# Regrouped DRAM layout of the one-hot count tables (`a_tab`, `gw_tab`), with matching padding fills, gather loops, load path and `sweep` splitting

A Trainium2 kernel in raw Bass, reviewed for correctness before it was run.

## The reference

~~~python
import numpy as np
import jax
import jax.numpy as jnp
def _softmax(x, axis=-1):
    return jax.nn.softmax(x, axis=axis)
def _gelu(x):
    return jax.nn.gelu(x, approximate=True)
def _silu(x):
    return jax.nn.silu(x)
def _sigmoid(x):
    return jax.nn.sigmoid(x)
def _layernorm(x, axis=-1, eps=1e-05):
    m = jnp.mean(x, axis=axis, keepdims=True)
    v = jnp.var(x, axis=axis, keepdims=True)
    return (x - m) / jnp.sqrt(v + eps)
def _scatter_add(tgt, idx, src, axis=0):
    return tgt.at[idx].add(src)
def _segment_sum(src, seg, n):
    return jax.ops.segment_sum(src, seg, n)
kernel_name = 'mk_gnn_preln_d2_gnn_r8_5e7029'
def setup_inputs(seed: int=0):
    np.random.seed(seed)
    _w = jnp.asarray
    def _rec_inputs():
        import jax
        import jax.numpy as jnp
        _gk = jax.random.key(seed)
        x = -0.0001006 + 1 * jax.random.normal(jax.random.fold_in(_gk, 1), (12500, 48), jnp.float32)
        src = jax.random.randint(jax.random.fold_in(_gk, 2), (400000,), 0, 12500, jnp.int32)
        dst = jax.random.randint(jax.random.fold_in(_gk, 3), (400000,), 0, 12500, jnp.int32)
        _o = jnp.argsort(dst, stable=True)
        src = src[_o]
        dst = dst[_o]
        edge_attr_16 = 0.000196303 + 1.00016 * jax.random.normal(jax.random.fold_in(_gk, 11), (400000, 16), jnp.float32)
        return (x, src, dst, edge_attr_16)
    x, src, dst, edge_attr_16 = _rec_inputs()
    def _L0_gnn_setup():
        import jax, jax.numpy as jnp
        import numpy as np
        N_NODES = 12500
        N_EDGES = 200000
        IN_F = 48
        OUT_F = 48
        key = jax.random.key(seed)
        k1, k2, k3, k4 = jax.random.split(key, 4)
        x = jax.random.normal(k1, (N_NODES, IN_F), dtype=jnp.float32)
        edge_index = jax.random.randint(k2, (2, N_EDGES), 0, N_NODES, dtype=jnp.int32)
        bound = 1.0 / np.sqrt(IN_F)
        W = jax.random.uniform(k3, (OUT_F, IN_F), minval=-bound, maxval=bound, dtype=jnp.float32)
        b = jax.random.uniform(k4, (OUT_F,), minval=-bound, maxval=bound, dtype=jnp.float32)
        return {'x': x, 'edge_index': edge_index, 'W': W, 'b': b}
    _L0_gnn_all = _L0_gnn_setup()
    _L0_gnn_in = {k: v for k, v in _L0_gnn_all.items() if k in ('W', 'b')}
    del _L0_gnn_all
    def _L1_gnn_setup():
        import jax, jax.numpy as jnp
        import numpy as np
        N_NODES = 12500
        N_EDGES = 200000
        N_FEAT = 48
        N_EDGE_FEAT = 16
        HIDDEN = 128
        key = jax.random.key(seed)
        ks = jax.random.split(key, 8)
        tot = 2 * N_FEAT + N_EDGE_FEAT
        s1 = 1.0 / np.sqrt(tot)
        s2 = 1.0 / np.sqrt(HIDDEN)
        return {'x': jax.random.normal(ks[0], (N_NODES, N_FEAT), dtype=jnp.float32), 'edge_index': jax.random.randint(ks[1], (2, N_EDGES), 0, N_NODES, dtype=jnp.int64), 'edge_feat': jax.random.normal(ks[2], (N_EDGES, N_EDGE_FEAT), dtype=jnp.float32), 'W1': jax.random.normal(ks[3], (tot, HIDDEN), dtype=jnp.float32) * s1, 'b1': jnp.zeros((HIDDEN,), dtype=jnp.float32), 'W2': jax.random.normal(ks[4], (HIDDEN, HIDDEN), dtype=jnp.float32) * s2, 'b2': jnp.zeros((HIDDEN,), dtype=jnp.float32), 'W3': jax.random.normal(ks[5], (HIDDEN, N_FEAT), dtype=jnp.float32) * s2, 'b3': jnp.zeros((N_FEAT,), dtype=jnp.float32)}
    _L1_gnn_all = _L1_gnn_setup()
    _L1_gnn_in = {k: v for k, v in _L1_gnn_all.items() if k in ('W1', 'b1', 'W2', 'b2', 'W3', 'b3')}
    del _L1_gnn_all
    return {'x': x, 'src': src, 'dst': dst, 'edge_attr_16': edge_attr_16, 'L0_gnn_W': _L0_gnn_in['W'], 'L0_gnn_b': _L0_gnn_in['b'], 'L1_gnn_W1': _L1_gnn_in['W1'], 'L1_gnn_b1': _L1_gnn_in['b1'], 'L1_gnn_W2': _L1_gnn_in['W2'], 'L1_gnn_b2': _L1_gnn_in['b2'], 'L1_gnn_W3': _L1_gnn_in['W3'], 'L1_gnn_b3': _L1_gnn_in['b3']}
def reference(x, src, dst, edge_attr_16, L0_gnn_W, L0_gnn_b, L1_gnn_W1, L1_gnn_b1, L1_gnn_W2, L1_gnn_b2, L1_gnn_W3, L1_gnn_b3):
    import jax
    import jax.numpy as jnp
    def _L0_gnn_ref(x, edge_index, W, b):
        import jax, jax.numpy as jnp
        import numpy as np
        N_NODES = 12500
        N_EDGES = 200000
        IN_F = 48
        OUT_F = 48
        row, col = (edge_index[0], edge_index[1])
        n = x.shape[0]
        deg = jnp.bincount(row, length=n).astype(x.dtype)
        deg_inv_sqrt = jnp.where(deg > 0, jax.lax.rsqrt(jnp.where(deg > 0, deg, 1.0)), 0.0)
        norm = deg_inv_sqrt[row] * deg_inv_sqrt[col]
        msg = norm[:, None] * x[col]
        agg = jax.ops.segment_sum(msg, row, num_segments=n)
        out = agg @ W.T + b
        return jax.nn.relu(out)
    def _L1_gnn_ref(x, edge_index, edge_feat, W1, b1, W2, b2, W3, b3):
        import jax, jax.numpy as jnp
        import numpy as np
        N_NODES = 12500
        N_EDGES = 200000
        N_FEAT = 48
        N_EDGE_FEAT = 16
        HIDDEN = 128
        source = edge_index[0]
        target = edge_index[1]
        edge = jnp.concatenate([x[source], x[target], edge_feat], axis=-1)
        h = jax.nn.relu(edge @ W1 + b1)
        h = jax.nn.relu(h @ W2 + b2)
        message = h @ W3 + b3
        n = x.shape[0]
        msum = jax.ops.segment_sum(message, target, num_segments=n)
        cnt = jax.ops.segment_sum(jnp.ones((target.shape[0],), dtype=x.dtype), target, num_segments=n)
        update = msum / jnp.maximum(cnt, 1.0)[:, None]
        return x + update
    edge_index = jnp.stack([src, dst])
    h = jnp.maximum(_layernorm(x, axis=-1), 0.0)
    x = x + _L0_gnn_ref(h, edge_index, L0_gnn_W, L0_gnn_b)
    h = jnp.maximum(_layernorm(x, axis=-1), 0.0)
    x = x + _L1_gnn_ref(h, edge_index, edge_attr_16, L1_gnn_W1, L1_gnn_b1, L1_gnn_W2, L1_gnn_b2, L1_gnn_W3, L1_gnn_b3)
    return x
_drawn_inputs = setup_inputs
def setup_inputs(seed=0):
    import zlib
    import numpy as np
    out = dict(_drawn_inputs(seed))
    spreads = {'L1_gnn_b1': (0.0, 0.338), 'L1_gnn_b2': (0.0, 0.1), 'L1_gnn_b3': (0.0, 0.1)}
    factors = {'edge_attr_16': 3.114}
    for name, (base, spread) in spreads.items():
        noise = np.random.default_rng([zlib.crc32(name.encode()), seed]).standard_normal(out[name].shape)
        drawn = base * np.exp(spread * noise) if base else spread * noise
        out[name] = jnp.asarray(drawn.astype(out[name].dtype))
    for name, factor in factors.items():
        out[name] = (out[name] * factor).astype(out[name].dtype)
    return out
~~~

## The kernel before

This version passed the check below.

Parts that the change does not touch are left out, as marked.

~~~python
from contextlib import ExitStack
import concourse.bass as bass
from concourse import mybir
P = 128
GROUP = 4
UNROLL = 4
DEPTH = 8
PLANES = 3
SPAN = 32
WIN_TILES = 2
WIN = 11
FOLD = 11
SEG = 1152
ROUND = 12
CHUNK = SEG // 3
READ = 4
PAD_NODE = 1 << 20
EPS = 1e-5
ALU = mybir.AluOpType
ACT = mybir.ActivationFunctionType
AX = mybir.AxisListType
F32 = mybir.dt.float32
# ... lines 23 to 25 left out
def divisor(n, most):
    return max(d for d in range(1, most + 1) if n % d == 0)
def paced(eng, steps, body, unroll=UNROLL):
    for s in range(unroll):
        body(s, s)
    with eng.Fori(1, steps // unroll - 1) as r:
        for s in range(unroll):
            body(eng.snap(r * unroll + s), s)
    for s in range(unroll):
        body(steps - unroll + s, s)
def wait_past(eng, sem, value):
    if not isinstance(value, int) or value > 0:
        eng.wait_ge(sem, value)
def lagged(eng, steps, lag, body):
    head = lag + lag % 2
    pairs = max(0, steps - head) // 2
    for k in range(head):
        body(k, k % 2)
    if pairs:
        with eng.Fori(head // 2, head // 2 + pairs) as r:
            for s in range(2):
                body(eng.snap(r * 2 + s), s)
    for k in range(head + 2 * pairs, steps + lag):
        body(k, k % 2)
def sweep(eng, windows, lag, body):
    units = -(-windows // (ROUND * FOLD)) * FOLD
    half = units // 2
    def built(r):
        return max(0, min(ROUND, windows - r * ROUND))
    def like(r):
        return built(r), r // half
    body(0, None, None, built(0), 0, 0)
    if lag > 1:
        with eng.Fori(1, lag) as r:
            body(r, None, None, ROUND, 0, 0)
    for sb in range(units // FOLD):
        u = sb * FOLD
        lo = 0
        while lo < FOLD:
            hi = lo + 1
            while 0 < lo and hi < FOLD and like(u + hi + lag) == like(u + lo + lag):
                hi += 1
            n, home = like(u + lo + lag)
            if hi - lo == 1:
                body(u + lo + lag, u + lo, lo, n, sb, home)
            else:
                with eng.Fori(lo, hi) as k:
                    body(eng.snap(k + (u + lag)), eng.snap(k + u), k, n, sb, home)
            lo = hi
def in_slot(q, slot, slots, per):
    return (q - slot) * (per // slots) + (slot // slots + 1) * per
def build_gnn(nc, x, src_col, dst_col, dst_row, edge_t, w0_t, b0, w1ab, w1c, b1, w2, b2, w3, b3, out):
    N, F = out.shape
    NB = x.shape[0] // P
    NP = NB * P
    NPP = NP + P
    TP = src_col.shape[1]
    NG = TP // GROUP
    W = GROUP * P
    WH = W // 2
    EF = edge_t.shape[0]
    H = w2.shape[0]
    CB = divisor(NB, 7)
    NK = NB // CB
    HG = divisor(NG, 7)
    CHUNKS = NG // HG
    PARTS = [(NB * n // 4, NB * (n + 1) // 4) for n in range(4)]
    SCANS = (NG - 1).bit_length()
    GP = divisor(NG, P)
    GK = NG // GP
    NW = TP // WIN_TILES
    WK = GK * GROUP // WIN_TILES
    WE = WIN_TILES * P
    ROWS = WIN * FOLD
    BLKS = SEG // P
    OUT_F = PLANES * F
    NS = -(-NW // (ROUND * FOLD))
    NWP = NS * ROUND * FOLD
    LAG = FOLD + 2
    assert FOLD * SEG >= NP and ROWS <= P and NW % 2 == 0 and NW >= LAG * ROUND and BLKS == 9
    assert NG % UNROLL == 0 and NG % DEPTH == 0 and NG >= 3 * DEPTH and H == P
    def dram(name, shape, dt):
        return nc.dram_tensor(name, shape, dt).ap()
    sum_tab = dram("sum_tab", [NPP, F], F32)
    a_tab = [dram(f"a_tab{k}", [NWP // 2 // READ, ROWS, READ, SEG], BF16) for k in range(2)]
    gw_tab = dram("gw_tab", [NWP * WIN, OUT_F], BF16)
    g_tab = dram("g_tab", [NPP, PLANES * F], BF16)
    p_tab = dram("p_tab", [NPP, H], F32)
    q_tab = dram("q_tab", [NPP, PLANES * H], BF16)
    ext_tab = dram("ext_tab", [2, NW], F32)
    cnt_tab = dram("cnt_tab", [1, NP], F32)
    rel_row = dram("rel_row", [NG, W], BF16)
    def node_view(table):
        return table[0:NP, :].rearrange("(b p) f -> p b f", p=P)
    with ExitStack() as whole:
        def sb(name, shape, dt, ctx=whole):
            return ctx.enter_context(nc.sbuf_tensor(name, shape, dt))
        def ps(name, shape, dt, ctx):
            return ctx.enter_context(nc.psum_tensor(name, shape, dt))
        def sem(name, ctx=whole):
            return ctx.enter_context(nc.semaphore(name))
        any_turn = sem("any_turn")
        dst_rel = sb("dst_rel", [P, TP], F32)
        x1 = sb("x1", [P, NB, F], F32)
        big = sb("big", [P, max(FOLD * BLKS * OUT_F, NPP)], F32)
        sched = sb("sched", [1, 3, NG], I32)
        extra_total = sb("extra_total", [1, 1], I32)
# ... lines 133 to 153 left out
        seg_acc = big[:, 0:NPP]
        def linker(eng, chain):
            count = [0]
            def link(ins):
                count[0] += 1
                ins.then_inc(chain, 1)
                eng.wait_ge(chain, count[0])
            return link
        def center(dve, link, a, out_a, squares, st):
# ... lines 163 to 168 left out
            link(dve.tensor_scalar(st, st, 1.0 / F, EPS, ALU.mult, ALU.add))
        def load_base(eng, q):
            return eng.value_load(sched[0:1, 0, bass.ds(q, 1)], min_val=0, max_val=N - 1)
        def each_extra(eng, offset, body):
            total = eng.value_load(extra_total[0:1, 0:1], min_val=0, max_val=NB * NG)
            with eng.If(total > 0):
                with eng.Fori(0, NG) as q:
                    extra = eng.value_load(sched[0:1, 1, bass.ds(q, 1)], min_val=0, max_val=NB)
                    with eng.If(extra > 0):
                        before = eng.value_load(sched[0:1, 2, bass.ds(q, 1)], min_val=0, max_val=NB * NG)
                        base = load_base(eng, q)
                        with eng.Fori(0, extra) as x:
                            first = eng.snap(nc.s_assert_within(base + (x * P + offset), 0, NP))
                            body(eng.snap(before + x), q, first, x)
        def one_hots(dve, hot, dst, values=None):
            values = iota_b if values is None else values
            return dve.tensor_tensor(hot[:, :, :], values[:, :].unsqueeze(1).to_broadcast([P, GROUP, P]),
# ... lines 186 to 194 left out
        with ExitStack() as ctx:
# ... lines 196 to 203 left out
            NF = NB * F
# ... lines 205 to 234 left out
            rel_saved = sem("rel_saved", ctx)
            ext_saved = sem("ext_saved", ctx)
            ext_loaded = sem("ext_loaded", ctx)
            zero_ready = sem("zero_ready", ctx)
            zeroed = sem("zeroed", ctx)
            g_ready = sem("g_ready", ctx)
            g_saved = sem("g_saved", ctx)
            ids_copied = sem("ids_copied", ctx)
            digits_ready = sem("digits_ready", ctx)
            digits_copied = sem("digits_copied", ctx)
            pow_ask = sem("pow_ask", ctx)
            pow_done = sem("pow_done", ctx)
            act_ready = sem("act_ready", ctx)
            chain = sem("chain", ctx)
            pool_chain = sem("pool_chain", ctx)
            PADS = 2
            ZEROS = 3 + PADS
            assert WIN == FOLD and ((NWP - NW) * ROWS * SEG // P) % PADS == 0
            assert (NWP - NW) * ROWS * SEG // P // PADS <= 2 * NF and 0 < NWP - NW < READ * FOLD and NW % READ == 0 and NWP % (2 * READ) == 0
            block = ctx.enter_context(nc.Block())
            @block.sync
            def _(sp):
                sp.dma_start(row_view, dst_row.rearrange("(p k) (two e) -> p (k two) e", k=GK, two=2)).then_inc(row_loaded, 16)
                sp.dma_start(src_i[:, :], src_col).then_inc(loaded, 16)
                sp.dma_start(dst_i[:, :], dst_col).then_inc(loaded, 16)
                sp.dma_start(x1[:, :, :], x.rearrange("(b p) f -> p b f", p=P)).then_inc(x_loaded, 16)
                sp.wait_ge(ext_ready, 1)
                for k in range(2):
                    sp.dma_start(ext_tab[k:k + 1, :].rearrange("o (p k) -> p (o k)", k=WK),
                                 ext[:, k, :]).then_inc(ext_saved, 16)
                sp.wait_ge(ext_saved, 32)
                sp.wait_ge(digits_copied, 1)
                sp.dma_start(ext_bc, ext_tab.unsqueeze(0).to_broadcast([P, 2, NW])).then_inc(ext_loaded, 16)
                sp.wait_ge(rel_ready, 1)
                sp.dma_start(rel_row.rearrange("(p k) e -> p k e", k=GK), rel_b).then_inc(rel_saved, 16)
                sp.wait_ge(const_ready, 1)
                sp.dma_start(g_tab[NP:NPP, :], zero_b[:, 0:PLANES * F]).then_inc(g_saved, 16)
                sp.dma_start(q_tab[NP:NPP, :], zero_b[:, :]).then_inc(g_saved, 16)
                sp.dma_start(p_tab[NP:NPP, :], zero_b[:, 0:2 * H].bitcast(F32)).then_inc(g_saved, 16)
                for n, (a, z) in enumerate(PARTS):
                    sp.wait_ge(g_ready, n + 1)
                    sp.dma_start(node_view(g_tab)[:, a:z, :], g_planes[:, a:z, :]).then_inc(g_saved, 16)
                sp.wait_ge(rel_saved, 16)
                sp.wait_ge(g_saved, 48 + 16 * len(PARTS))
            @block.scalar
            def _(act):
                act.wait_ge(loaded, 32)
                act.copy(key_r[:, :], src_i[:, :])
                act.copy(dst_rel[:, :], dst_i[:, :]).then_inc(ids_copied, 1)
                act.wait_ge(digits_ready, 1)
                act.copy(lo_b[:, :], dst_i[:, :])
                act.copy(hi_b[:, :], src_i[:, :]).then_inc(digits_copied, 1)
                act.wait_ge(zero_ready, 1)
                act.wait_ge(ext_loaded, 16)
                act.dma_start(node_view(sum_tab), scratch).then_inc(zeroed, 16)
                act.dma_start(sum_tab[NP:NPP, :], scratch[:, 0, :]).then_inc(zeroed, 16)
                pad = a_tab[1][(NW - NWP // 2) // READ:NWP // 2 // READ, :, :, :].rearrange("q r w e -> (q r w e)")
                width = (NWP - NW) * ROWS * SEG // P
                for k in range(PADS):
                    act.dma_start(pad.rearrange("(p e) -> p e", p=P)[:, k * (width // PADS):(k + 1) * (width // PADS)],
                                  zeros[:, 0:width // PADS]).then_inc(zeroed, 16)
                last = gw_tab[(NWP - READ * FOLD) * WIN:NWP * WIN, :].rearrange("(w r) f -> w r f", w=READ)
                blank = (NWP - NW) // READ * WIN
                act.dma_start(last[:, ROWS - blank:ROWS, :].rearrange("w r f -> w (r f)"),
                              zeros[0:READ, 0:blank * OUT_F]).then_inc(zeroed, 16)
                act.wait_ge(pow_done, 1)
                for b in range(NB):
                    last = act.activation(act_in[:, b, :], act_in[:, b, :], ACT.Relu, scale=stat[:, b:b + 1])
                last.then_inc(act_ready, 1)
                act.wait_ge(zeroed, ZEROS * 16)
            @block.gpsimd
            def _(pool):
                link = linker(pool, pool_chain)
                pool.memset(big[:, 0:NF], 0.0).then_inc(zero_ready, 1)
                def iota(dst, steps, base, by_partition):
                    return pool.iota(dst, steps, base=base, channel_multiplier=by_partition,
                                     allow_small_or_imprecise_dtypes=True)
                iota(iota_b[:, :], [[1, P]], 0, 0)
                iota(digits[:, :, :], [[1, P], [0, GROUP]], 0, 0)
                iota(iota_r[:, :], [[1, SEG]], 0, 0)
                iota(block_base[:, :], [[P, NB + 1]], SPAN, 0)
                pool.iota(node_i[:, :], [[0, 1]], base=0, channel_multiplier=-(-512 // PLANES))
                iota(trash[:, :], [[0, 1]], NP, 1)
                pool.memset(half[:, :], -0.5)
                pool.memset(ones_f[:, :], 1.0)
                pool.memset(zero_b[:, :], 0.0)
# ... lines 321 to 324 left out
                link(pool.affine_select(ident_f[:, :], ident_f[:, :], [[-1, P]], ALU.not_equal, 1.0,
                                        base=0, channel_multiplier=1))
                link(pool.affine_select(below[:, :], below[:, :], [[1, P]], ALU.is_ge, 1.0,
                                        base=0, channel_multiplier=-1))
                link(pool.tensor_copy(ident_b[:, :], ident_f[:, :]))
                pool.tensor_scalar(ident_hi[:, :], ident_f[:, :], float(P), None, ALU.mult).then_inc(const_ready, 1)
                pool.wait_ge(pow_ask, 1)
                pool.tensor_tensor(stat[:, :], stat[:, :], half[:, :], ALU.pow).then_inc(pow_done, 1)
                for n, (a, z) in enumerate(PARTS):
                    pool.wait_ge(pow_ask, n + 2)
                    pool.tensor_tensor(deg_is[:, a:z], deg_is[:, a:z], half[:, a:z], ALU.pow).then_inc(pow_done, 1)
            @block.tensor
            def _(pe):
# ... lines 338 to 353 left out
            def _(dve):
                link = linker(dve, chain)
                dve.wait_ge(row_loaded, 16)
                dve.tensor_reduce(ext[:, 0, :], row_view, AX.X, ALU.min)
                dve.tensor_reduce(ext[:, 1, :], row_view, AX.X, ALU.max).then_inc(ext_ready, 1)
                dve.wait_ge(ext_ready, 1)
                link(dve.tensor_scalar(low_win[:, :], ext[:, 0, :], float(N - 1), None, ALU.min))
# ... lines 361 to 374 left out
                dve.wait_ge(ext_loaded, 16)
                def by_pair(row):
                    return row.rearrange("p (g two) -> p two g", two=2)
                link(dve.tensor_scalar(base_w, ext_bc[:, 0, :], float(N - 1), None, ALU.min))
# ... lines 379 to 424 left out
                dve.wait_ge(act_ready, 1)
                dve.wait_ge(zeroed, ZEROS * 16)
                for a, z in PARTS:
                    dve.tensor_scalar(deg_is[:, a:z], hist[:, a:z], 1.0, None, ALU.max).then_inc(pow_ask, 1)
                for n, (a, z) in enumerate(PARTS):
                    dve.wait_ge(pow_done, n + 2)
# ... lines 431 to 441 left out
        with ExitStack() as life:
# ... lines 443 to 451 left out
            with ExitStack() as ctx:
                acc_zero = sem("acc_zero", ctx)
                l_ready = sem("l_ready", ctx)
                r_ready = sem("r_ready", ctx)
                built = sem("built", ctx)
                kept = sem("kept", ctx)
                written = [sem(f"written{k}", ctx) for k in range(3)]
                gw_copied = sem("gw_copied", ctx)
                gw_whole = sem("gw_whole", ctx)
                gw_loaded = [sem(f"gw_loaded{k}", ctx) for k in range(3)]
                a_loaded = [sem(f"a_loaded{k}", ctx) for k in range(3)]
                unit_made = sem("unit_made", ctx)
                out_added = sem("out_added", ctx)
                scans = sem("scans", ctx)
                turn = any_turn
                block = ctx.enter_context(nc.Block())
                EVACS = 3
                SHIFT = 4
                PAIRS = ROUND // 2
                HEAD = ROWS // 16 * 16
                SB_WINDOWS = ROUND * FOLD
                assert NS % 2 == 0 and NWP // 2 >= LAG * ROUND
                a_quads = [t.rearrange("(k q) (d a) w e -> k (q d) a (w e)", q=FOLD, a=FOLD) for t in a_tab]
                def evac_of(i, c):
                    return EVACS * (i // 2) + (3 * (i % 2) + c) // 2
                def parts_of(sb_index, slot):
                    pairs = min((sb_index + 1) * SB_WINDOWS, NW) // 2
                    return 32 * ((pairs - slot + 2) // 3)
                @block.gpsimd
                def _(pool):
                    link = linker(pool, scans)
                    pool.memset(big[:, :], 0.0).then_inc(acc_zero, 1)
                    for k in range(NS * ROUND // READ):
                        quads = min(FOLD, NW // READ - k * FOLD)
                        with pool.Fori(0, quads) as q:
                            for j in range(READ):
                                w = pool.snap(q * READ + (k * FOLD * READ + j))
                                base = pool.value_load(sched_w[0:1, bass.ds(w, 1)], min_val=0, max_val=N - 1)
                                row = pool.snap(q * WIN + (k * READ + j) * ROWS)
                                pool.dma_start(gw_tab[bass.ds(row, WIN), :], g_tab[bass.ds(base, WIN), :]
                                               ).then_inc(gw_copied, 16)
                        if (k + 1) % (ROUND // READ) == 0:
                            pool.wait_ge(gw_copied, 16 * (k * FOLD + quads) * READ)
                            pool.sem_inc(gw_whole, 1)
                    link(pool.tensor_copy(count_f[:, :], sched[:, 1, :]))
                    link(pool.tensor_copy(scan[0][:, :], sched[:, 1, :]))
                    for n in range(SCANS):
                        old, new, d = scan[n % 2], scan[1 - n % 2], 1 << n
                        link(pool.tensor_tensor(new[:, d:], old[:, d:], old[:, 0:NG - d], ALU.add))
                        link(pool.tensor_copy(new[:, 0:d], old[:, 0:d]))
                    scanned = scan[SCANS % 2]
                    link(pool.tensor_tensor(count_f[:, :], scanned[:, :], count_f[:, :], ALU.subtract))
                    link(pool.tensor_copy(sched[:, 2, :], count_f[:, :]))
                    link(pool.tensor_copy(extra_total[:, :], scanned[:, NG - 1:NG]))
                @block.sync
                def _(sp):
                    def save(r, p, home):
                        slot = p % 3
                        sp.wait_ge(kept, (r * PAIRS + p + 1) * EVACS)
                        sp.sem_inc(turn, 1)
                        quad = r * (ROUND // READ) + (p // 2 - home * (NWP // 2 // READ))
                        to = a_tab[home][bass.ds(quad, 1), :, p % 2 * 2:p % 2 * 2 + 2, :].rearrange("o r w e -> (o r) w e")
                        for a, z in ((0, HEAD), (HEAD, ROWS)):
                            sp.dma_start(to[a:z, :, :], stage[slot][a:z, :, :]).then_inc(written[slot], 16)
                    def load(u, seg, k):
                        if not isinstance(u, int) or u > 0:
                            sp.wait_ge(unit_made, (u - 1) * ROUND + READ * (k + 1))
                            sp.sem_inc(turn, 1)
                        if isinstance(seg, int) and seg == 0:
                            if k == 0:
                                for slot in range(3):
                                    sp.wait_ge(written[slot], parts_of(u // FOLD, slot))
                                    sp.sem_inc(turn, 1)
                                sp.wait_ge(gw_whole, u // FOLD + 1)
                                sp.sem_inc(turn, 1)
                            rows = bass.ds((u // FOLD * ROUND + READ * k) * ROWS, READ * ROWS)
                            sp.dma_start(gw[0:ROWS, READ * k:READ * (k + 1), :],
                                         gw_tab[rows, :].rearrange("(j r) f -> r j f", j=READ)).then_inc(gw_loaded[k], 16)
                        return READ * k
                    def body(r, u, seg, n, sb_index, home):
                        for k in range(3):
                            for p in (2 * k, 2 * k + 1):
                                if 2 * p < n:
                                    save(r, p, home)
                            if u is not None:
                                at = load(u, seg, k)
                                quads = sb_index * (ROUND // READ) + k
                                half = NS // 2 * (ROUND // READ)
                                got = a_quads[quads // half][quads % half, :, bass.ds(seg, 1), :].rearrange("r o e -> r (o e)")
                                for a, z in ((0, HEAD), (HEAD, ROWS)):
                                    sp.dma_start(a_got[a:z, at:at + READ, :].rearrange("r j e -> r (j e)"), got[a:z, :]).then_inc(a_loaded[k], 16)
                    sweep(sp, NW, LAG - 1, body)
                @block.scalar
                def _(act):
                    def body(r, n):
                        for p in range(n // 2):
                            slot = p % 3
                            for k in range(EVACS):
                                e = r * (PAIRS * EVACS) + (p * EVACS + k)
                                half = (p * EVACS + k) % 2
                                if k == 0:
                                    wait_past(act, written[slot], r * (2 * 32) + p // 3 * 32)
                                    act.sem_inc(turn, 1)
                                act.wait_ge(built, e + 1)
                                flat = stage[slot][0:ROWS, :, :].rearrange("p w e -> p (w e)")
                                act.copy(flat[:, 2 * k * CHUNK:2 * (k + 1) * CHUNK].rearrange("p (b e) -> p b e", b=2),
                                         a_ps[0:ROWS, 2 * half:2 * half + 2, 0:CHUNK]).then_inc(kept, 1)
                    body(0, ROUND)
                    with act.Fori(1, NW // ROUND) as r:
                        body(r, ROUND)
                    body(NW // ROUND, NW % ROUND)
                @block.tensor
                def _(pe):
                    def build(r, i, c):
# ... lines 566 to 576 left out
                            pe.sem_inc(turn, 1)
                        if place == 0:
                            wait_past(pe, kept, e - 1)
                        for j in range(WIN_TILES):
                            last = pe.matmul(a_ps[0:ROWS, n % 2 * 2 + place, 0:CHUNK],
                                             lhs[:, :, i % 2 * WIN_TILES + j],
                                             tile_r[i % 4 * WIN_TILES + j][:, c * CHUNK:(c + 1) * CHUNK],
                                             start=(j == 0), stop=(j == WIN_TILES - 1))
                        if place == 1:
                            last.then_inc(built, 1)
                    def unit(u, seg, i, c):
                        if i == 0:
                            wait_past(pe, out_added, u * 3 + (c - 2))
                            pe.sem_inc(turn, 1)
                        if i % READ == 0 and c == 0:
                            pe.wait_ge(a_loaded[i // READ], u * 32 + 32)
                            pe.sem_inc(turn, 1)
                            if isinstance(seg, int) and seg == 0:
                                pe.wait_ge(gw_loaded[i // READ], (u // FOLD + 1) * 16)
                                pe.sem_inc(turn, 1)
                        for b in range(3):
                            last = pe.matmul(out_ps[:, c, b * OUT_F:(b + 1) * OUT_F],
                                             a_got[0:ROWS, i, (3 * c + b) * P:(3 * c + b + 1) * P], gw[0:ROWS, i, :],
                                             start=(i == 0 and b == 0), stop=(i == ROUND - 1),
                                             skip_group_check=True)
                        if c == 2:
                            last.then_inc(unit_made, 1)
                    def body(r, u, seg, n, sb_index, home):
                        for turn_of in range(3 * ROUND):
                            if turn_of // 3 < n:
                                build(r, turn_of // 3, turn_of % 3)
                            if u is not None:
                                for k in range(3 * ROUND):
                                    if SHIFT + k * (3 * ROUND - SHIFT) // (3 * ROUND) == turn_of:
                                        unit(u, seg, k // 3, k % 3)
                    sweep(pe, NW, LAG, body)
                @block.vector
                def _(dve):
                    def one_hots_l(r, i):
                        pair = r * PAIRS + i // 2
                        wait_past(dve, built, pair * EVACS - 6)
                        shape = [P, ROWS, 2 * WIN_TILES]
                        key = key_l[:, bass.ds(pair * (2 * WIN_TILES), 2 * WIN_TILES)]
                        dve.tensor_tensor(pair_l[i // 2 % 3][:, :, :], digits[:, 0:ROWS, :],
                                          key.unsqueeze(1).to_broadcast(shape), ALU.is_equal).then_inc(l_ready, 1)
                    def one_hots_r(r, i):
                        wait_past(dve, built, (r * PAIRS + i // 2) * EVACS + (i % 2 - 4))
                        dve.sem_inc(turn, 1)
                        for j in range(WIN_TILES):
                            t = (r * ROUND + i) * WIN_TILES + j
                            dve.tensor_scalar(tile_r[i % 4 * WIN_TILES + j][:, :], iota_r[:, :],
                                              key_r[:, bass.ds(t, 1)], None, ALU.is_equal).then_inc(r_ready, 1)
                    def add_out(u, seg, later):
                        for c in range(3):
                            if c == 0:
# ... lines 632 to 634 left out
                            if later:
                                dve.wait_ge(out_added, u * 3 + (c + 1 - 3 * FOLD))
                            elif isinstance(u, int) and u == 0:
                                dve.wait_ge(acc_zero, 1)
                            dve.tensor_tensor(at, at, out_ps[:, c, 0:3 * OUT_F].rearrange("p (b f) -> p b f", b=3),
                                              ALU.add).then_inc(out_added, 1)
                    def body(r, u, seg, n, sb_index, home):
                        for i in range(ROUND):
                            if i < n:
# ... lines 644 to 657 left out
        with ExitStack() as life:
# ... lines 659 to 680 left out
            with ExitStack() as ctx:
# ... lines 682 to 696 left out
                LOADS = 2
                STEPS = 7
                OFFSET = WIN
                @block.sync
                def _(sp):
                    def extra(e, q, first, x):
                        sp.wait_ge(done, e + 1)
                        sp.sem_inc(turns[0], 1)
                        sp.dma_start(g_win[:, :], g_tab[bass.ds(first, P), :]).then_inc(loaded, 16)
                        sp.dma_start(src_x[:, :], in_group(src_col, q)).then_inc(loaded, 16)
                    each_extra(sp, OFFSET, extra)
                @block.scalar
                def _(act):
                    def extra(e, q, first, x):
                        act.wait_ge(front_made, e + 1)
                        act.copy(hot_t[:, :], t_ps[:, :]).then_inc(hot_t_ready, 1)
                        act.wait_ge(rows_made, e + 1)
                        act.copy(rows[:, :, :], rows_ps[:, :, :]).then_inc(rows_kept, 1)
                        act.wait_ge(comb_made, e + 1)
                        act.copy(vals[:, :, :], comb_ps[:, :, :]).then_inc(vals_ready, 1)
# ... lines 717 to 779 left out
                def _(pool):
                    pool.sem_inc(done, 1)
                    def extra(e, q, first, x):
                        pool.wait_ge(vals_ready, e + 1)
                        pool.wait_ge(idx_ready, e + 1)
                        for j in range(GROUP):
                            pool.sem_inc(turns[3], 1)
                            pool.indirect_dma_start(sum_tab, bass.IndirectOffsetOnAxis(idx[:, j:j + 1], 0),
                                                    vals[:, j, :], None, compute_op=ALU.add).then_inc(scattered, 16)
                            pool.wait_ge(scattered, e * (GROUP * 16) + (j + 1) * 16)
                        pool.sem_inc(done, 1)
# ... lines 791 to 798 left out
        with ExitStack() as ctx:
# ... lines 800 to 850 left out
            W_LOADS = 10
            SUMS = 3
            DEEP = 4
            def live(k):
                return not isinstance(k, int) or 0 <= k < NK
            def blocks(k):
                return bass.ds(k * CB, CB)
            def landed(k, s):
                return (k - s) * 8 + 16
            @block.sync
            def _(sp):
                def load(k, s):
                    wait_past(sp, agg_ready, k - 1)
                    sp.sem_inc(turns, 1)
                    sp.dma_start(part[s][:, :, :], node_view(sum_tab)[:, blocks(k), :]).then_inc(part_loaded[s], 16)
                def weight(dst, src):
                    sp.dma_start(dst, src).then_inc(w_loaded, 16)
# ... lines 868 to 880 left out
                def turn(k, s):
                    if not isinstance(k, int) or k + 2 < NK:
                        load(k + 2, s)
                    if live(k - DEEP):
                        n, o = k - DEEP, s
                        sp.wait_ge(plane_ready, (n + 1) * PLANES)
                        sp.sem_inc(turns, 1)
                        sp.dma_start(node_view(p_tab)[:, blocks(n), :], p_out[o][:, :, :]).then_inc(stored[o], 16)
                        sp.dma_start(node_view(q_tab)[:, blocks(n), :],
                                     q_out[o][:, :, :, :].rearrange("p b k h -> p b (k h)")).then_inc(stored[o], 16)
# ... lines 891 to 894 left out
            def _(pool):
                pool.memset(w1c_sb[:, :], 0.0).then_inc(w1c_zero, 1)
                def turn(k, s):
# ... lines 898 to 903 left out
                    if live(k - 2):
# ... lines 905 to 907 left out
                        at = x1[:, blocks(n), :]
                        pool.tensor_tensor(at, at, h_blk[s][:, :, :], ALU.add).then_inc(h_kept, 1)
                    if live(k):
                        pool.wait_ge(agg_ready, k + 1)
                        pool.sem_inc(turns_pool, 1)
                        at = out_acc[:, blocks(k), :]
                        pool.tensor_tensor(at, at, at, ALU.subtract).then_inc(acc_clear, 1)
                lagged(pool, NK, DEEP, turn)
                pool.wait_ge(h_kept, NK)
# ... lines 917 to 980 left out
            def _(dve):
# ... lines 982 to 986 left out
                nodes = [P, CB, F]
                def stepper(base):
                    count = [0]
                    def link(ins):
                        count[0] += 1
                        ins.then_inc(steps, 1)
                        dve.wait_ge(steps, base + count[0])
                        dve.sem_inc(turns_dve, 1)
                    return link
                STEPS = 7
# ... lines 997 to 1001 left out
                def turn(k, s):
# ... lines 1003 to 1028 left out
                    if live(k - 2):
# ... lines 1030 to 1036 left out
                        dve.wait_ge(scaled, n + 1)
                        dve.tensor_scalar(h_blk[s][:, :, :], y_h[:, :, :], 0.0, None, ALU.max).then_inc(h_ready, 1)
                    if live(k - 3):
                        subtract_planes(k - 3, 1 - s, 0)
# ... lines 1041 to 1071 left out
        QR = PLANES * SPAN
        cnt_acc = sb("cnt_acc", [1, NPP], F32)
        with ExitStack() as life:
            PAIRS = DEPTH // 2
            PAIR_LOADS = 3
# ... lines 1077 to 1097 left out
            with ExitStack() as ctx:
# ... lines 1099 to 1121 left out
                def _(sp):
                    sp.wait_ge(ef_zero, 1)
                    sp.dma_start(cnt_acc[:, :], zero_b[:, 0:2 * NPP // P].bitcast(F32)).then_inc(cnt_zero, 16)
                    def node_rows(q, s):
                        base = load_base(sp, q)
                        sp.dma_start(q_win[s][:, :], q_rows[bass.ds(base * PLANES, QR), :]).then_inc(q_loaded[s], 16)
                    def step(q, s):
                        if s % 2:
# ... lines 1130 to 1132 left out
                        sp.sem_inc(sp_turns, 1)
                        sp.dma_start(idx[j][:, :], src_col[:, bass.ds(q * GROUP, 2 * GROUP)]).then_inc(pair_loaded[j], 16)
                        pair = q // 2 if isinstance(q, int) else sp.snap(q >> 1)
                        sp.dma_start(rel[j][:, :], rel_pairs[bass.ds(pair, 1), :].to_broadcast([QR, 2 * W])
                                     ).then_inc(pair_loaded[j], 16)
                        sp.dma_start(ef[j][0:EF, :], edge_t[:, bass.ds(q * W, 2 * W)]).then_inc(pair_loaded[j], 16)
                        node_rows(q, s)
                        node_rows(q + 1, s + 1)
# ... lines 1141 to 1229 left out
            with ExitStack() as ctx:
# ... lines 1231 to 1245 left out
                LOADS = 3
                OFFSET = SPAN
                @block.sync
                def _(sp):
                    def extra(e, q, first, x):
                        sp.wait_ge(done, e + 1)
                        sp.sem_inc(turns[0], 1)
                        sp.dma_start(idx[0][:, 0:GROUP], in_group(src_col, q)).then_inc(loaded, 16)
                        sp.dma_start(ef[0][0:EF, 0:W], edge_t[:, bass.ds(q * W, W)]).then_inc(loaded, 16)
                        sp.dma_start(q_x[:, :], q_tab[bass.ds(first, P), :]).then_inc(loaded, 16)
                    each_extra(sp, OFFSET, extra)
                @block.gpsimd
# ... lines 1258 to 1307 left out
        with ExitStack() as ctx:
# ... lines 1309 to 1350 left out
            def _(dve):
                dve.wait_ge(cnt_made, 1)
                dve.tensor_scalar(has_edge[:, :], cnt_ps[:, :], 1.0, None, ALU.min).then_inc(cnt_steps, 1)
                dve.tensor_scalar(inv_cnt[:, :], cnt_ps[:, :], 1.0, None, ALU.max).then_inc(cnt_steps, 1)
                dve.wait_ge(cnt_steps, 2)
                dve.reciprocal(inv_cnt[:, :], inv_cnt[:, :]).then_inc(cnt_steps, 1)
# ... lines 1357 to 1414 left out
def kernel(**inputs):
# ... lines 1416 to 1421 left out
    args = [nc.dram_tensor(f"in_{k}", v.shape, mybir.dt.from_np(v.dtype), kind="ExternalInput").ap()
            for k, v in arrays.items()]
    out = nc.dram_tensor("out_0", inputs["x"].shape, F32, kind="ExternalOutput").ap()
# ... lines 1425 to 1428 left out
~~~

## The change

The intermediate table `a_tab` is laid out so that each group of FOLD × READ windows is stored as 128 partition rows by FOLD segments. Each third (READ windows) of a unit's operand then arrives in one 128-partition DMA instead of a 112-row and a 9-row DMA. To fit this, row block `q` of a group holds round `q` of a super-block, and `gw_tab`, its gather loops and the zero fills follow the same order. `sweep` now splits its loops at every FOLD rounds, so the super-block index `home` is a compile-time constant in each body.

~~~diff
--- before.py
+++ after.py
@@ -48,17 +48,19 @@
     for k in range(head + 2 * pairs, steps + lag):
         body(k, k % 2)
 def sweep(eng, windows, lag, body):
     units = -(-windows // (ROUND * FOLD)) * FOLD
-    half = units // 2
     def built(r):
         return max(0, min(ROUND, windows - r * ROUND))
     def like(r):
-        return built(r), r // half
+        return built(r), r // FOLD
     body(0, None, None, built(0), 0, 0)
-    if lag > 1:
-        with eng.Fori(1, lag) as r:
-            body(r, None, None, ROUND, 0, 0)
+    for lo, hi in ((1, min(lag, FOLD)), (FOLD, lag)):
+        if hi - lo == 1:
+            body(lo, None, None, ROUND, 0, lo // FOLD)
+        elif hi > lo:
+            with eng.Fori(lo, hi) as r:
+                body(r, None, None, ROUND, 0, lo // FOLD)
     for sb in range(units // FOLD):
         u = sb * FOLD
         lo = 0
         while lo < FOLD:
@@ -106,9 +108,9 @@
     assert NG % UNROLL == 0 and NG % DEPTH == 0 and NG >= 3 * DEPTH and H == P
     def dram(name, shape, dt):
         return nc.dram_tensor(name, shape, dt).ap()
     sum_tab = dram("sum_tab", [NPP, F], F32)
-    a_tab = [dram(f"a_tab{k}", [NWP // 2 // READ, ROWS, READ, SEG], BF16) for k in range(2)]
+    a_tab = [dram(f"a_tab{k}", [NWP // 2 // READ // FOLD, P, FOLD, READ, SEG], BF16) for k in range(2)]
     gw_tab = dram("gw_tab", [NWP * WIN, OUT_F], BF16)
     g_tab = dram("g_tab", [NPP, PLANES * F], BF16)
     p_tab = dram("p_tab", [NPP, H], F32)
     q_tab = dram("q_tab", [NPP, PLANES * H], BF16)
@@ -246,12 +248,13 @@
             pow_done = sem("pow_done", ctx)
             act_ready = sem("act_ready", ctx)
             chain = sem("chain", ctx)
             pool_chain = sem("pool_chain", ctx)
-            PADS = 2
-            ZEROS = 3 + PADS
-            assert WIN == FOLD and ((NWP - NW) * ROWS * SEG // P) % PADS == 0
-            assert (NWP - NW) * ROWS * SEG // P // PADS <= 2 * NF and 0 < NWP - NW < READ * FOLD and NW % READ == 0 and NWP % (2 * READ) == 0
+            GROUPS = ROUND // READ
+            PIECES = NWP // 2 // READ // FOLD
+            BLANK = [len([q for q in range(FOLD) if ((NS - 1) * FOLD + q) * ROUND + g * READ >= NW]) for g in range(GROUPS)]
+            ZEROS = 2 + GROUPS + sum(BLANK)
+            assert 0 < min(BLANK) and max(BLANK) * WIN * OUT_F <= 2 * NF and READ * SEG <= 2 * NF and NW % READ == 0 and NS % 2 == 0
             block = ctx.enter_context(nc.Block())
             @block.sync
             def _(sp):
                 sp.dma_start(row_view, dst_row.rearrange("(p k) (two e) -> p (k two) e", k=GK, two=2)).then_inc(row_loaded, 16)
@@ -287,17 +290,17 @@
                 act.wait_ge(zero_ready, 1)
                 act.wait_ge(ext_loaded, 16)
                 act.dma_start(node_view(sum_tab), scratch).then_inc(zeroed, 16)
                 act.dma_start(sum_tab[NP:NPP, :], scratch[:, 0, :]).then_inc(zeroed, 16)
-                pad = a_tab[1][(NW - NWP // 2) // READ:NWP // 2 // READ, :, :, :].rearrange("q r w e -> (q r w e)")
-                width = (NWP - NW) * ROWS * SEG // P
-                for k in range(PADS):
-                    act.dma_start(pad.rearrange("(p e) -> p e", p=P)[:, k * (width // PADS):(k + 1) * (width // PADS)],
-                                  zeros[:, 0:width // PADS]).then_inc(zeroed, 16)
-                last = gw_tab[(NWP - READ * FOLD) * WIN:NWP * WIN, :].rearrange("(w r) f -> w r f", w=READ)
-                blank = (NWP - NW) // READ * WIN
-                act.dma_start(last[:, ROWS - blank:ROWS, :].rearrange("w r f -> w (r f)"),
-                              zeros[0:READ, 0:blank * OUT_F]).then_inc(zeroed, 16)
+                for g, blank in enumerate(BLANK):
+                    lost = blank * WIN
+                    for z in range(ROWS - lost, ROWS, WIN):
+                        rows = a_tab[1][PIECES - GROUPS + g, z:z + WIN, :, :, :]
+                        act.dma_start(rows.rearrange("r a w e -> (r a) (w e)"), zeros[0:ROWS, 0:READ * SEG]
+                                      ).then_inc(zeroed, 16)
+                    blocks = gw_tab.rearrange("(k r) f -> k r f", r=ROWS)[NS * ROUND - ROUND + g * READ:][0:READ]
+                    act.dma_start(blocks[:, ROWS - lost:ROWS, :].rearrange("j r f -> j (r f)"),
+                                  zeros[0:READ, 0:lost * OUT_F]).then_inc(zeroed, 16)
                 act.wait_ge(pow_done, 1)
                 for b in range(NB):
                     last = act.activation(act_in[:, b, :], act_in[:, b, :], ACT.Relu, scale=stat[:, b:b + 1])
                 last.then_inc(act_ready, 1)
@@ -470,9 +473,10 @@
                 PAIRS = ROUND // 2
                 HEAD = ROWS // 16 * 16
                 SB_WINDOWS = ROUND * FOLD
                 assert NS % 2 == 0 and NWP // 2 >= LAG * ROUND
-                a_quads = [t.rearrange("(k q) (d a) w e -> k (q d) a (w e)", q=FOLD, a=FOLD) for t in a_tab]
+                a_rows = [t.rearrange("k r a w e -> k r a (w e)") for t in a_tab]
+                GROUPS = ROUND // READ
                 def evac_of(i, c):
                     return EVACS * (i // 2) + (3 * (i % 2) + c) // 2
                 def parts_of(sb_index, slot):
                     pairs = min((sb_index + 1) * SB_WINDOWS, NW) // 2
@@ -480,20 +484,21 @@
                 @block.gpsimd
                 def _(pool):
                     link = linker(pool, scans)
                     pool.memset(big[:, :], 0.0).then_inc(acc_zero, 1)
-                    for k in range(NS * ROUND // READ):
-                        quads = min(FOLD, NW // READ - k * FOLD)
-                        with pool.Fori(0, quads) as q:
-                            for j in range(READ):
-                                w = pool.snap(q * READ + (k * FOLD * READ + j))
-                                base = pool.value_load(sched_w[0:1, bass.ds(w, 1)], min_val=0, max_val=N - 1)
-                                row = pool.snap(q * WIN + (k * READ + j) * ROWS)
-                                pool.dma_start(gw_tab[bass.ds(row, WIN), :], g_tab[bass.ds(base, WIN), :]
-                                               ).then_inc(gw_copied, 16)
-                        if (k + 1) % (ROUND // READ) == 0:
-                            pool.wait_ge(gw_copied, 16 * (k * FOLD + quads) * READ)
-                            pool.sem_inc(gw_whole, 1)
+                    for k in range(NS):
+                        end = min((k + 1) * SB_WINDOWS, NW)
+                        for g in range(GROUPS):
+                            rows = len([q for q in range(FOLD) if (k * FOLD + q) * ROUND + g * READ < NW])
+                            with pool.Fori(0, rows) as q:
+                                for j in range(READ):
+                                    w = pool.snap(q * ROUND + (k * SB_WINDOWS + g * READ + j))
+                                    base = pool.value_load(sched_w[0:1, bass.ds(w, 1)], min_val=0, max_val=N - 1)
+                                    row = pool.snap(q * WIN + (k * ROUND + g * READ + j) * ROWS)
+                                    pool.dma_start(gw_tab[bass.ds(row, WIN), :], g_tab[bass.ds(base, WIN), :]
+                                                   ).then_inc(gw_copied, 16)
+                        pool.wait_ge(gw_copied, 16 * end)
+                        pool.sem_inc(gw_whole, 1)
                     link(pool.tensor_copy(count_f[:, :], sched[:, 1, :]))
                     link(pool.tensor_copy(scan[0][:, :], sched[:, 1, :]))
                     for n in range(SCANS):
                         old, new, d = scan[n % 2], scan[1 - n % 2], 1 << n
@@ -508,10 +513,11 @@
                     def save(r, p, home):
                         slot = p % 3
                         sp.wait_ge(kept, (r * PAIRS + p + 1) * EVACS)
                         sp.sem_inc(turn, 1)
-                        quad = r * (ROUND // READ) + (p // 2 - home * (NWP // 2 // READ))
-                        to = a_tab[home][bass.ds(quad, 1), :, p % 2 * 2:p % 2 * 2 + 2, :].rearrange("o r w e -> (o r) w e")
+                        group = home % (NS // 2) * GROUPS + p // 2
+                        to = a_tab[home // (NS // 2)][group, bass.ds(r * WIN - home * ROWS, WIN), :,
+                                                      p % 2 * 2:p % 2 * 2 + 2, :].rearrange("d a w e -> (d a) w e")
                         for a, z in ((0, HEAD), (HEAD, ROWS)):
                             sp.dma_start(to[a:z, :, :], stage[slot][a:z, :, :]).then_inc(written[slot], 16)
                     def load(u, seg, k):
                         if not isinstance(u, int) or u > 0:
@@ -534,13 +540,12 @@
                                 if 2 * p < n:
                                     save(r, p, home)
                             if u is not None:
                                 at = load(u, seg, k)
-                                quads = sb_index * (ROUND // READ) + k
-                                half = NS // 2 * (ROUND // READ)
-                                got = a_quads[quads // half][quads % half, :, bass.ds(seg, 1), :].rearrange("r o e -> r (o e)")
-                                for a, z in ((0, HEAD), (HEAD, ROWS)):
-                                    sp.dma_start(a_got[a:z, at:at + READ, :].rearrange("r j e -> r (j e)"), got[a:z, :]).then_inc(a_loaded[k], 16)
+                                group = sb_index % (NS // 2) * GROUPS + k
+                                got = a_rows[sb_index // (NS // 2)][group, :, bass.ds(seg, 1), :].rearrange("r o e -> r (o e)")
+                                sp.dma_start(a_got[:, at:at + READ, :].rearrange("r j e -> r (j e)"), got
+                                             ).then_inc(a_loaded[k], 16)
                     sweep(sp, NW, LAG - 1, body)
                 @block.scalar
                 def _(act):
                     def body(r, n):
@@ -588,9 +593,9 @@
                         if i == 0:
                             wait_past(pe, out_added, u * 3 + (c - 2))
                             pe.sem_inc(turn, 1)
                         if i % READ == 0 and c == 0:
-                            pe.wait_ge(a_loaded[i // READ], u * 32 + 32)
+                            pe.wait_ge(a_loaded[i // READ], u * 16 + 16)
                             pe.sem_inc(turn, 1)
                             if isinstance(seg, int) and seg == 0:
                                 pe.wait_ge(gw_loaded[i // READ], (u // FOLD + 1) * 16)
                                 pe.sem_inc(turn, 1)
~~~

## The check

The check is the build for the chip, then a run in the instruction-level simulator with its race detector on. The run must end, and the outputs must be finite and agree with the reference within bounds. The ways it can end:

A. it passes
B. a data race: two accesses to the same memory (SBUF, PSUM or DRAM) that nothing orders, a PSUM bank conflict among them
C. a semaphore race: a wait that different increments can meet, or an increment or clear that is not ordered with a wait and can change what the wait sees
D. deadlock or hang: instructions wait on each other for ever, whether the build finds the cycle, the simulator stops, or the run times out
E. NaN or inf turns up in an output or on the way
F. wrong values: finite, but they differ from the reference by more than the check allows
G. a read of memory that was never written or still holds another tile's data, or an access out of bounds
H. the build refuses the kernel: no space, an operand or instruction that the hardware rules do not allow, or a check of the builder such as low-precision accumulation
I. the chip stops the program with an error

## The review, before the run

Sizes used, assuming the edge list is padded to NG = 784 groups: TP = 3136, NW = 1568, NS = 12, NWP = 1584, ROWS = 121, NB = 98, NF = 4704.

**Layout agreement.**
- `save` sends pair `p` of round `r` to group `home % 6 * 3 + p // 2`, rows `r * WIN - home * ROWS` onward, window columns `p % 2 * 2` onward. Row 11q+d, column j of group k therefore holds window sb·132 + 12q + 4k + j.
- Pool fills `gw_tab` block `k * ROUND + g * READ + j`, rows `q * WIN`, from window `q * ROUND + (k * SB_WINDOWS + g * READ + j)`. This is the same map.
- `load` reads block sb·12 + 4k + j, so both matmul operands agree.
- The `"d a w e -> (d a) w e"` merge is legal: the d stride is 50688 = 11 × 4608.

**`sweep`.**
- For SP the lag is 12: `body(0)`, Fori(1,11) with home 0, then `body(11)` with home 1. In the main loop, lo = 0..9 gives home sb+1 and lo = 10 gives sb+2.
- For PE the lag is 13: the prologue tail is Fori(11,13), and lo = 9, 10 gives home sb+2.
- Round 130 builds 8 windows and round 131 builds none. Homes 12 and 13 occur only with n = 0, so `save` never indexes `a_tab[2]`.
- Dynamic rows stay in 0..110, plus 11, inside 128.

**Padding.**
- BLANK = [1, 1, 2], so ZEROS = 2 + 3 + 4 = 9. The DMAs issued are 2 for `sum_tab`, 4 for `a_tab` and 3 for `gw_tab`, which is 9.
- Pieces 15, 16 and 17 are those of super-block 11. Rows 110..120, and also 99..109 for g = 2, are exactly the unbuilt windows.
- The source widths 4608 and 3168 fit in 2·NF = 9408.
- The zero source is protected as before by `dve.wait_ge(zeroed, ZEROS * 16)`.

**Semaphores.**
- `a_loaded[k]` now gets one DMA per unit, and PE waits `u * 16 + 16`. The next load on that semaphore waits for `unit_made`, which follows PE's earlier wait. Two such DMAs are never in flight together.
- `written` still gets 32 per save, matching `parts_of` and ScalarE's wait. A slot's next save cannot start until its last one landed, because ScalarE waits on `written[slot]` before refilling the stage.
- `gw_copied`: 11·132 + (10+10+9)·4 = 1568 = NW, matching `16 * end` at the last super-block.

**Order of a_tab writes and reads.** At segment 0, k = 0, SP waits for all pairs of the super-block on all three slots. All of those saves were issued earlier in SP's own order, since the load runs in round 11·sb + 12. There is no cycle. Each super-block has its own pieces, so nothing is overwritten.

**Buffer reuse.** `a_got` and `gw` are rewritten only after the unchanged `unit_made` wait.

**Shapes.** `a_got[:, at:at + READ, :]` needs a 128-partition allocation. That line is not shown, but the explicit `[0:ROWS]` slices elsewhere imply one. `[...:][0:READ]` relies on indexing with fewer subscripts than dimensions. Each table is 233 MB, close to its earlier size. By the Trainium skill's page "DMA: Bandwidth & Descriptors", 128 partitions spread over 16 engines while 121 would use 11, which explains the padded row count.

**Least trusted place.** The load `sp.dma_start(a_got[:, at:at + READ, :]..., got)` copies rows 121..127 of each group. No save or zero fill ever writes those rows, so the simulator holds NaN there and the NaN lands in `a_got` partitions 121..127. Every shown consumer slices `a_got[0:ROWS, i, ...]` and `gw[0:ROWS, i, :]`, so the NaN takes no part in a contraction. The copy keeps its dtype and does no arithmetic. It fails only if the check rejects a DMA that moves unwritten bytes.

**Numerics.** The windows are summed in another order, with the same bf16 operands and fp32 accumulation.

Chances: A 0.66, B 0.04, C 0.03, D 0.03, E 0.09, F 0.03, G 0.08, H 0.04, I 0.00.

Forecast: A

## The result

The version produced NaN or inf.

~~~text
NonfiniteError: a_tab0 has 32256 nan elements, 5.46875%
~~~

## The repair

A later version passed the same check. Against the failing version:

~~~diff
--- before.py
+++ after.py
@@ -246,19 +246,19 @@
             digits_copied = sem("digits_copied", ctx)
             pow_ask = sem("pow_ask", ctx)
             pow_done = sem("pow_done", ctx)
             act_ready = sem("act_ready", ctx)
             chain = sem("chain", ctx)
             pool_chain = sem("pool_chain", ctx)
             GROUPS = ROUND // READ
             PIECES = NWP // 2 // READ // FOLD
             BLANK = [len([q for q in range(FOLD) if ((NS - 1) * FOLD + q) * ROUND + g * READ >= NW]) for g in range(GROUPS)]
-            ZEROS = 2 + GROUPS + sum(BLANK)
+            ZEROS = 2 + GROUPS + sum(BLANK) + 2 * FOLD
             assert 0 < min(BLANK) and max(BLANK) * WIN * OUT_F <= 2 * NF and READ * SEG <= 2 * NF and NW % READ == 0 and NS % 2 == 0
             block = ctx.enter_context(nc.Block())
             @block.sync
             def _(sp):
                 sp.dma_start(row_view, dst_row.rearrange("(p k) (two e) -> p (k two) e", k=GK, two=2)).then_inc(row_loaded, 16)
                 sp.dma_start(src_i[:, :], src_col).then_inc(loaded, 16)
                 sp.dma_start(dst_i[:, :], dst_col).then_inc(loaded, 16)
                 sp.dma_start(x1[:, :, :], x.rearrange("(b p) f -> p b f", p=P)).then_inc(x_loaded, 16)
                 sp.wait_ge(ext_ready, 1)
@@ -285,18 +285,23 @@
                 act.copy(key_r[:, :], src_i[:, :])
                 act.copy(dst_rel[:, :], dst_i[:, :]).then_inc(ids_copied, 1)
                 act.wait_ge(digits_ready, 1)
                 act.copy(lo_b[:, :], dst_i[:, :])
                 act.copy(hi_b[:, :], src_i[:, :]).then_inc(digits_copied, 1)
                 act.wait_ge(zero_ready, 1)
                 act.wait_ge(ext_loaded, 16)
                 act.dma_start(node_view(sum_tab), scratch).then_inc(zeroed, 16)
                 act.dma_start(sum_tab[NP:NPP, :], scratch[:, 0, :]).then_inc(zeroed, 16)
+                for t in a_tab:
+                    for a in range(FOLD):
+                        act.dma_start(t[:, ROWS:P, a, :, :].rearrange("k r w e -> k r (w e)"),
+                                      zeros[0:PIECES, 0:READ * SEG].unsqueeze(1).to_broadcast(
+                                          [PIECES, P - ROWS, READ * SEG])).then_inc(zeroed, 16)
                 for g, blank in enumerate(BLANK):
                     lost = blank * WIN
                     for z in range(ROWS - lost, ROWS, WIN):
                         rows = a_tab[1][PIECES - GROUPS + g, z:z + WIN, :, :, :]
                         act.dma_start(rows.rearrange("r a w e -> (r a) (w e)"), zeros[0:ROWS, 0:READ * SEG]
                                       ).then_inc(zeroed, 16)
                     blocks = gw_tab.rearrange("(k r) f -> k r f", r=ROWS)[NS * ROUND - ROUND + g * READ:][0:READ]
                     act.dma_start(blocks[:, ROWS - lost:ROWS, :].rearrange("j r f -> j (r f)"),
                                   zeros[0:READ, 0:lost * OUT_F]).then_inc(zeroed, 16)
~~~

## Which parts matter

Each of these was run through the same check:

- only the part of the repair at lines 255 to 255 (from `ZEROS = 2 + GROUPS + sum(BLANK)`) of the failing version: deadlocked ("DeadlockException: Deadlock detected! / simulate(): machine quiescent with 20 timeline(s) still parked — deadlock: /   core 0 I-229: parked on SemWait { wait: SyncWait { sync_type: semaphore, id: 119, ant_name: Some("pow_ask"), wait_mode: sem_ge_imm, wait_value: Some(2), wait_reg: None }, receive_overhead_ns: 35 }")
- only the part of the repair at lines 294 to 294 (from `for g, blank in enumerate(BLANK):`) of the failing version: failed with a semaphore race ("SemaphoreRace: Activation (I-526) waits for semaphore $113 zeroed >= 144, which can be met by Activation (I-88) (incremented it to 16), Activation (I-89) (incremented it to 32), Activation (I-90) (incremented it to 48), Activation (I-91) (incremented it to 64), Activation (I-92) (incremented it to 80), Activation (I-93) (incremented it to 96), Activation (I-94) (incremented it to 112), Activation (I-95) (incremented it to 128), Activation (I-96) (incremented it to 144) and also by Activation (I-110) (incremented it to 368), Activation (I-111) (incremente")

## Why

The fault is a load that reads seven rows of each `a_tab` group that nothing writes. The change gave the table P = 128 rows per group: `[NWP // 2 // READ // FOLD, P, FOLD, READ, SEG]`. Only ROWS = WIN * FOLD = 121 of them carry data.

Every shown writer stops at row 120:

- `save` writes WIN rows starting at `r * WIN - home * ROWS`, so its starts run from 0 to 110 and its last row is 120.
- The zero fill loops over `range(ROWS - lost, ROWS, WIN)`, so it ends at row 120 too. It also touches only `a_tab[1]`.

The reader was widened. The old load copied `got[a:z, :]` in the ranges `(0, HEAD)` and `(HEAD, ROWS)`. The new one takes all rows with `[group, :, bass.ds(seg, 1), :]` and copies them into `a_got[:, at:at + READ, :]`. Rows 121 to 127 still hold the simulator's NaN.

The message fits one such load exactly. One operand is 128 × READ × SEG = 128 × 4 × 1152 = 589,824 elements. Seven rows of 4,608 make 32,256, which is 7/128 or 5.46875%. The whole table has the same fraction of unwritten rows but far more elements, so the count points to a single load's source. The name `a_tab0` fits as well, since super-blocks 0 to 5 use table 0 and are loaded first. The message does not print which load it was.

The repair needs both of its parts.

- The new loop `for t in a_tab:` / `for a in range(FOLD):` zeroes `t[:, ROWS:P, a, :, :]` for all pieces of both tables. That is 2 × 11 = 22 DMAs, and it gives the seven rows a defined value.
- `+ 2 * FOLD` raises ZEROS from 9 to 31, so the waits go from 144 to 496. ScalarE's closing `act.wait_ge(zeroed, ZEROS * 16)` then covers all fills before its part of the first block ends.

With the fill alone, 31 DMAs increment `zeroed` while the wait stays at 144. The report lists nine increments, I-88 to I-96, that reach 144, and others such as I-110 that reach 368. The wait can be met by different sets of these increments and no longer proves that every fill has landed, so the run ends in a semaphore race. It does not show separately that the NaN is gone.

With the count alone, only 9 × 16 = 144 ever arrives against a wait of 496. In VectorE's code `dve.wait_ge(zeroed, ZEROS * 16)` stands before the loop whose `tensor_scalar(...)` carries `.then_inc(pow_ask, 1)`. GpSimd's `pool.wait_ge(pow_ask, n + 2)` therefore stays parked at 2, which is the timeline printed. That VectorE is parked on `zeroed` is read from the code, as the quoted report stops before showing it. This run stops before any `a_tab` load and says nothing about the NaN.

The repair defines the bytes that the load reads. It does not change the sums: the matmul in `unit` uses `a_got[0:ROWS, i, ...]` and `gw[0:ROWS, i, :]`. In that sense it meets the check's objection and corrects no wrong result that the shown code would produce.

Restricting the load again to rows `0:ROWS` on both sides should also remove the report (not run). The earlier version, which loaded only those rows, passed. The `sweep` split, the gather order and the `gw_tab` fills are not touched by the repair and have nothing to do with the fault.

## On a chip

Probably harmless on a chip: rows 121 to 127 would carry whatever DRAM held into `a_got`, and the matmul in `unit` reads only `a_got[0:ROWS, ...]`. This rests on the code that is printed; no chip run is shown, and some lines of that block are left out.

## The review in hindsight

The review found the place and the cause, then chose A instead of E. It wrote that "No save or zero fill ever writes those rows, so the simulator holds NaN there", which is the fault. What went wrong is the weight given to the sentences that close that paragraph: "The copy keeps its dtype and does no arithmetic. It fails only if the check rejects a DMA that moves unwritten bytes."

The condition it names is the one that came true. The review took it as unlikely (E 0.09, G 0.08) without grounds for that. The check looked at the DMA's source operand, whatever the later matmul slices away.

The code gave a reason for caution before any run. The old table had only `ROWS` rows per group and its two load DMAs ended there, while the new load reads all 128 rows of a table whose writers still end at `ROWS`. Having established that the read brings in NaN, the review should have put E first.

Its count was right: ZEROS = 9 is confirmed by the `zeroed >= 144` in the race report.

## What to carry to other kernels

When a load is widened to a padded shape, list the rows that each writer of the source covers and compare them with the rows that the load reads. Unwritten padding that is only copied and never computed on was still reported as NaN by this check.

When fills are added under a shared semaphore, a wait that is meant to cover all of them must grow by exactly their increments. Here more increments without a larger wait gave a semaphore race, and a larger wait without the increments gave a deadlock.
